# A change to a kernel

A Trainium2 kernel in Tile. Each change is traced through the code before it is run; then its result is given, and at the end why.

## The inputs

The reference program's inputs, by name, type and shape:

~~~text
r_batch_user: int32 [16384, 69]
r_batch_label: int32 [16384, 1]
L0_rec_emb: float32 [100001, 96]
L0_rec_W1: float32 [384, 64]
L0_rec_b1: float32 [64]
L0_rec_a1: float32 [64]
L0_rec_W2: float32 [64, 16]
L0_rec_b2: float32 [16]
L0_rec_W3: float32 [16, 1]
L0_rec_b3: float32 [1]
L0_rec_Wf1: float32 [1056, 200]
L0_rec_bf1: float32 [200]
L0_rec_af1: float32 [200]
L0_rec_Wf2: float32 [200, 80]
L0_rec_bf2: float32 [80]
L0_rec_af2: float32 [80]
L0_rec_Wf3: float32 [80, 1]
L0_rec_bf3: float32 [1]
L0_rec_window: float32 [10, 69]
~~~

## The kernel

This version passes the check below.

~~~python
from contextlib import ExitStack
import numpy as np
import concourse.bass as bass
import concourse.tile as tile
from concourse import mybir
from concourse._compat import with_exitstack
from concourse.masks import make_identity
F32 = mybir.dt.float32
I32 = mybir.dt.int32
U8 = mybir.dt.uint8
AF = mybir.ActivationFunctionType
ALU = mybir.AluOpType
PSUM = bass.MemoryType.PSUM
P = 128
B, F, E, G = 16384, 69, 96, 10
ITEM_NUM = 100000
H1, H2 = 64, 16
D1, D2 = 200, 80
DH = D1 // 2
BLK = 512
NBLK = B // BLK
FM = 64
NTAIL = F - FM
NS = BLK // FM
NMAIN = BLK // NS
NCH = NMAIN + NTAIL
NQ = BLK // P
NT = NCH * 4
NCOL = NT + NQ
NPAIR = NBLK * NCH // 2
S_DICE = float(1.0 / np.sqrt(1.0 + 1e-9))
S_BN = float(1.0 / np.sqrt(1.0 + 1e-5))
POOL_LAG = 9
NIDS = 4
EARLY = 20
CLOSE = 8
ROW_BYTES = 4 * E
SLOT = 3
SP_CHUNKS = [2 * (10 * s + 8) + 1 for s in range(109)]
SP_RING = 4
ACT_CHUNKS = [2 * (8 * s + 11) for s in range(136)]
ACT_RING = 3
ACT_ROWS = 16
ACT_STEPS = -(-P // ACT_ROWS)
SINGLES = SP_CHUNKS + ACT_CHUNKS
NSB = (len(SINGLES) + P - 1) // P
NSEM = 8
RING_BYTES = 4096
def chunk_of(c):
    n, k = divmod(c, NCH)
    if n == NBLK - 1 and k >= EARLY:
        k = NMAIN + k - EARLY if k < EARLY + NTAIL else k - NTAIL
    return n, k
class Pack:
    def __init__(self, **shapes):
        self.places, self.width = {}, 0
        for name, (row, n, m) in shapes.items():
            self.places[name] = slice(row, row + n), slice(self.width, self.width + m)
            self.width += m
    def of(self, tile, name):
        p, c = self.places[name]
        return tile[p, c]
    def fill(self, **values):
        t = np.zeros((P, self.width), np.float32)
        for name, v in values.items():
            p, c = self.places[name]
            t[p, c] = v
        return t
NEAR = Pack(
    W1=(0, E, 4 * H1),
    b1=(E, 1, H1),
    a1=(0, P, 1),
    W2T=(0, H2, 2 * H1),
    W3=(0, H2, 1),
    b2=(0, H2, 1),
    b3=(0, P, 1),
    wtile=(0, P, 2 * G),
)
FAR = Pack(
    wrow=(0, E, NTAIL * G),
    Wf1=(0, E, (G + 1) * D1),
    Wf2=(0, DH, 2 * D2),
    Wf3=(0, D2, 1),
    bf1=(0, DH, 2),
    af1=(0, DH, 2),
    bf2=(0, D2, 1),
    af2=(0, D2, 1),
    bf3=(0, P, 1),
)
@with_exitstack
def rec_kernel(
    ctx: ExitStack,
    tc: tile.TileContext,
    idx0: bass.AP,
    idx: bass.AP,
    emb: bass.AP,
    rows: bass.AP,
    single_rows: bass.AP,
    near: bass.AP,
    far: bass.AP,
    out: bass.AP,
    ring: bass.AP,
):
    nc = tc.nc
    row_bytes = rows.bitcast(U8).rearrange("(o n) k -> o (n k)", o=1)
    const = ctx.enter_context(tc.tile_pool(name="const", bufs=1))
    ipool = ctx.enter_context(tc.tile_pool(name="ipool", bufs=2))
    upool = ctx.enter_context(tc.tile_pool(name="upool", bufs=17))
    tpool = ctx.enter_context(tc.tile_pool(name="tpool", bufs=4))
    ypool = ctx.enter_context(tc.tile_pool(name="ypool", bufs=7))
    rpool = ctx.enter_context(tc.tile_pool(name="rpool", bufs=2))
    bpool = ctx.enter_context(tc.tile_pool(name="bpool", bufs=2))
    xpool = ctx.enter_context(tc.tile_pool(name="xpool", bufs=1))
    def by_field(ap):
        return ap.rearrange("e (s o) -> e s o", o=1).to_broadcast([ap.shape[0], NS, FM])
    ids = {0: const.tile([P, NCOL], I32, name="ids0")}
    nc.sync.dma_start(out=ids[0], in_=idx0)
    def load_ids(n):
        t = ipool.tile([P, NIDS, NCOL], I32, tag="ids", name=f"ids{n}")
        nc.sync.dma_start(out=t.rearrange("p b n -> p (b n)"), in_=idx[(n - 1) // NIDS])
        for k in range(NIDS):
            ids[n + k] = t[:, k, :]
    offsets = const.tile([P, NSB, P], I32, name="offsets")
    nc.sync.dma_start(out=offsets.rearrange("p b r -> p (b r)"), in_=single_rows)
    nc.vector.tensor_scalar(offsets, offsets, 3, None, ALU.mult)
    nc.vector.tensor_scalar(offsets, offsets, 7, None, ALU.logical_shift_left)
    wn = const.tile([P, NEAR.width], F32, name="wn")
    nc.sync.dma_start(out=wn, in_=near)
    wf = const.tile([P, FAR.width], F32, name="wf")
    nc.sync.dma_start(out=wf, in_=far)
    ident = const.tile([P, P], F32, name="ident")
    make_identity(nc, ident)
    w1 = NEAR.of(wn, "W1").rearrange("e (k h) -> e k h", h=H1)
    Cq = const.tile([E + 1, H1], F32, name="Cq")
    nc.vector.tensor_add(Cq[0:E, :], w1[:, 0, :], w1[:, 2, :])
    nc.vector.tensor_copy(Cq[E : E + 1], NEAR.of(wn, "b1"))
    Wp = w1[:, 3, :]
    As = [const.tile([P, NMAIN // 4, H1], F32, name=f"A{i}") for i in range(2)]
    nc.vector.tensor_sub(As[0][0:E, 0, :], w1[:, 1, :], w1[:, 2, :])
    nc.vector.tensor_copy(As[0][0:E, 1:, :], As[0][0:E, 0:1, :].to_broadcast([E, NMAIN // 4 - 1, H1]))
    nc.vector.tensor_copy(As[1][0:E], As[0][0:E])
    A = As[0][0:E, 0, :]
    uTs = [[const.tile([P, 512], F32, name=f"uT{v}_{i}") for i in range(3)] for v in range(4)]
    def ones():
        for i in range(3):
            for v in range(4):
                nc.vector.tensor_copy(
                    uTs[v][i][E:P, :].rearrange("e (s f) -> e s f", f=FM),
                    by_field(ident[E:P, E + v * NS : E + (v + 1) * NS]),
                )
    qTs = []
    for i in range(2):
        t = const.tile([E + 1, BLK], F32, name=f"qT{i}")
        nc.vector.memset(t[E : E + 1, :], 1.0)
        qTs.append(t)
    a1c = NEAR.of(wn, "a1")
    na1c = const.tile([P, 1], F32, name="na1c")
    nc.vector.tensor_scalar(na1c, a1c, -1.0, 1.0, ALU.mult, ALU.add)
    w3 = NEAR.of(wn, "W3")
    w3b = const.tile([H2, E], F32, name="w3b")
    nc.vector.tensor_copy(w3b, w3.to_broadcast([H2, E]))
    b2m = const.tile([H2, P], F32, name="b2m")
    nc.vector.tensor_copy(b2m, NEAR.of(wn, "b2").to_broadcast([H2, P]))
    v2 = const.tile([P, 32], F32, name="v2")
    nc.vector.memset(v2, 0.0)
    vrep = const.tile([P, E], F32, name="vrep")
    bb = const.tile([P, 1], F32, name="bb")
    R = NEAR.of(wn, "wtile")
    wr = FAR.of(wf, "wrow").rearrange("e (f g) -> e f g", g=G)
    wf1 = FAR.of(wf, "Wf1").rearrange("e (k n) -> e k n", n=D1)
    wf2 = FAR.of(wf, "Wf2").rearrange("e (k n) -> e k n", n=D2)
    wf3 = FAR.of(wf, "Wf3")
    bf1c = [FAR.of(wf, "bf1")[:, i : i + 1] for i in range(2)]
    af1c = [FAR.of(wf, "af1")[:, i : i + 1] for i in range(2)]
    bf2c = FAR.of(wf, "bf2")
    af2c = FAR.of(wf, "af2")
    bf3c = FAR.of(wf, "bf3")
    res = const.tile([P, NBLK * NQ], F32, name="res")
    def dice_weights(b, a, name):
        sb, sa, sna = (const.tile(list(b.shape), F32, name=f"{name}_{k}") for k in range(3))
        nc.vector.tensor_scalar_mul(sb, b, S_BN * S_DICE)
        nc.vector.tensor_scalar_mul(sa, a, S_BN)
        nc.vector.tensor_scalar(sna, a, -S_BN, S_BN, ALU.mult, ALU.add)
        return sb, sa, sna
    dice1 = [dice_weights(b, a, f"dice1_{i}") for i, (b, a) in enumerate(zip(bf1c, af1c))]
    dice2 = dice_weights(bf2c, af2c, "dice2")
    with tc.tile_pool(name="prep_ps", bufs=1, space=PSUM) as pps:
        pv = pps.tile([P, E], F32, name="pv")
        nc.tensor.matmul(pv, NEAR.of(wn, "W2T"), w3b, start=True, stop=True)
        nc.vector.tensor_copy(vrep, pv)
        for i in range(2):
            nc.vector.tensor_copy(v2[i * H1 : (i + 1) * H1, i : i + 1], pv[i * H1 : (i + 1) * H1, 0:1])
        pb = pps.tile([P, 1], F32, name="pb")
        nc.tensor.matmul(pb, b2m, w3, start=True, stop=True)
        nc.vector.tensor_add(bb, pb, NEAR.of(wn, "b3"))
    ps_tr = ctx.enter_context(tc.tile_pool(name="ps_tr", bufs=2, space=PSUM))
    ps_h = ctx.enter_context(tc.tile_pool(name="ps_h", bufs=2, space=PSUM))
    ps_x = ctx.enter_context(tc.tile_pool(name="ps_x", bufs=2, space=PSUM))
    ps_acc = ctx.enter_context(tc.tile_pool(name="ps_acc", bufs=1, space=PSUM))
    acc = ps_acc.tile([E, 3, 2, NS, G], F32, tag="acc", name="acc")
    ps_m = ctx.enter_context(tc.tile_pool(name="ps_m", bufs=1, space=PSUM))
    V = const.tile([E, NTAIL, D1], F32, name="V")
    def tail_weights(f):
        nc.vector.tensor_scalar_mul(V[:, f, :], wf1[:, 0, :], wr[:, f, 0:1])
        for g in range(1, G):
            nc.vector.scalar_tensor_tensor(
                V[:, f, :], wf1[:, g, :], wr[:, f, g : g + 1], V[:, f, :], ALU.mult, ALU.add
            )
    def gather(table, dst, index):
        nc.gpsimd.indirect_dma_start(
            out=dst,
            out_offset=None,
            in_=table,
            in_offset=bass.IndirectOffsetOnAxis(ap=index, axis=0),
        )
    places = {}
    class Singles:
        def __init__(self, name, engine, kind, chunks, first, buffers, group):
            self.name, self.engine, self.kind, self.group = name, engine, kind, group
            self.chunks, self.first, self.buffers = chunks, first, buffers
            self.sems = [tc.alloc_semaphore(f"{name}{k}") for k in range(NSEM)]
            self.given = [0] * NSEM
        def load(self, s, start):
            i, stop = self.first + s, min(P, start + self.group)
            _, values = nc.values_load_multi_w_load_instructions(
                offsets[i % P : i % P + 1, i // P, start:stop],
                engines=[self.kind],
                min_val=0,
                max_val=ITEM_NUM * ROW_BYTES,
                skip_runtime_bounds_check_because="offsets of rows of the table",
            )
            self.values = dict(enumerate(values, start))
        def fetch(self, s, start, stop):
            b, k = self.buffers[s % len(self.buffers)], s % NSEM
            for r in range(start, stop):
                if r % self.group == 0:
                    self.load(s, r)
                d = self.engine.dma_start(
                    out=ring[r : r + 1, b], in_=row_bytes[:, bass.ds(self.values[r], ROW_BYTES)]
                ).then_inc(self.sems[k], 16)
                tc.no_tile_sem_insts.add(d.ins.name)
                tc.declare_no_dep(d.ins, group=f"ring{b}", reason="a buffer's readers have waited for its rows")
                fresh.setdefault(b, []).append(d.ins)
            if stop == P:
                for ins in fresh.pop(b):
                    tc.add_to_no_dep_group(f"ring{b}", ins)
                self.given[k] += 16 * P
                places[self.chunks[s]] = b, self.sems[k], self.given[k]
    fresh = {}
    def single(c, t):
        return places.get(c) if t == SLOT else None
    def wait_for_single(c, t):
        if single(c, t):
            nc.tensor.wait_ge(*single(c, t)[1:])
    def read_rows(op, out, u, c, t, other, **how):
        at = single(c, t)
        ins = op(out, ring[:, at[0]].bitcast(F32) if at else u[:, 4 * (c % 2) + t, :], other, **how)
        if at:
            tc.declare_no_dep(ins.ins, group=f"ring{at[0]}", reason="waited for by semaphore")
    def head_gather(n):
        q = bpool.tile([P, NQ, E], F32, tag="q", name=f"q{n}")
        for k in range(NQ):
            gather(emb, q[:, k, :], ids[n][:, NT + k : NT + k + 1])
        return q
    def head_turn(n, q):
        pq = ps_x.tile([E, BLK], F32, tag="x", name=f"pq{n}")
        for k in range(NQ):
            nc.tensor.transpose(pq[:, k * P : (k + 1) * P], q[:, k, :], ident)
        nc.vector.tensor_copy(qTs[n % 2][0:E, 0:BLK], pq)
    def head_rows(n):
        for h in range(2):
            pc = ps_x.tile([P, NMAIN // 8, H1], F32, tag="x", name=f"pc{n}_{h}")
            for k in range(NMAIN // 8):
                x = (h * NMAIN // 8 + k) * 4 * NS
                nc.tensor.matmul(pc[E:P, k, :], qTs[n % 2][:, x : x + 4 * NS], Cq, start=True, stop=True)
            nc.scalar.copy(As[n % 2][E:P, h * NMAIN // 8 : (h + 1) * NMAIN // 8, :], pc[E:P])
    turns = [0] * 4
    def room(k):
        v = k % 4 if k < NMAIN else turns.index(min(turns))
        turns[v] += 1
        return uTs[v][turns[v] % len(uTs[v])]
    def fetch(i, between=None):
        u = upool.tile([P, 8, E], F32, tag="u", name=f"u{i}")
        uT = []
        quT = tpool.tile([E, 2, 512], F32, tag="quT", name=f"quT{i}")
        for j in range(2):
            if j == 1 and between:
                between()
            n, k = chunk_of(2 * i + j)
            ptr = ps_tr.tile([E, 512], F32, tag="tr", name=f"ptr{i}_{j}")
            for t in range(4):
                if single(2 * i + j, t):
                    wait_for_single(2 * i + j, t)
                else:
                    gather(rows, u[:, 4 * j + t, :], ids[n][:, 4 * k + t : 4 * k + t + 1])
                read_rows(nc.tensor.transpose, ptr[:, t * P : (t + 1) * P], u, 2 * i + j, t, ident)
            uT.append(room(k))
            nc.vector.tensor_copy(uT[j][0:E], ptr)
            q = qTs[n % 2][0:E]
            if k < NMAIN:
                nc.vector.tensor_tensor(
                    quT[:, j, :].rearrange("e (s f) -> e s f", f=FM),
                    ptr.rearrange("e (s f) -> e s f", f=FM),
                    by_field(q[:, k * NS : (k + 1) * NS]),
                    ALU.mult,
                )
            else:
                nc.vector.tensor_tensor(quT[:, j, :], ptr, q[:, 0:BLK], ALU.mult)
        return u, uT, quT
    def hidden(i, uT, quT):
        ph = ps_h.tile([P, 512], F32, tag="h", name=f"ph{i}")
        places = [chunk_of(2 * i + j) for j in range(2)]
        sums = [ph[j * H1 : (j + 1) * H1, :] for j in range(2)]
        for (n, k), p in zip(places, sums):
            if k >= NMAIN:
                nc.tensor.matmul(p, Cq, qTs[n % 2], start=True, stop=False)
        for j, ((n, k), p) in enumerate(zip(places, sums)):
            if k < NMAIN:
                nc.tensor.matmul(p, As[n % 2][:, k // 4, :], uT[j], start=True, stop=False)
            else:
                nc.tensor.matmul(p, A, uT[j][0:E], start=False, stop=False)
        for j, p in enumerate(sums):
            nc.tensor.matmul(p, Wp, quT[:, j, :], start=False, stop=True)
        y = ypool.tile([P, 512], F32, tag="y", name=f"y{i}")
        nc.scalar.activation(y, ph, AF.Sigmoid, scale=S_DICE)
        gates[i] = ph
        ys[i] = y
    def product(i):
        ph, y = gates.pop(i), ys[i]
        nc.vector.scalar_tensor_tensor(y, y, na1c, ph, ALU.mult, ALU.mult)
        nc.vector.scalar_tensor_tensor(y, ph, a1c, y, ALU.mult, ALU.add)
    def attend_rows(b, n):
        pr = ps_x.tile([P, 512], F32, tag="x", name=f"prow{b}")[0 : 32 * n]
        for k in range(n):
            nc.tensor.matmul(pr[32 * k : 32 * (k + 1), :], v2, ys[b + k], start=True, stop=True)
        row = rpool.tile([P, 512], F32, tag="row", name=f"row{b}")[0 : 32 * n]
        nc.scalar.copy(row, pr)
        bands[b] = row
    def attend_tail(i, j, y, uT):
        n, k = chunk_of(2 * i + j)
        pa = ps_x.tile([E, 512], F32, tag="x", name=f"pa{i}_{j}")
        nc.tensor.matmul(pa, vrep[j * H1 : (j + 1) * H1, :], y[j * H1 : (j + 1) * H1, :], start=True, stop=True)
        nc.vector.scalar_tensor_tensor(pres[n][:, k - NMAIN, :], pa, bb[0:E], uT[j][0:E], ALU.add, ALU.mult)
    def turn_band(b, n):
        row = bands.pop(b)
        pt = ps_x.tile([P, 4, n, 32], F32, tag="x", name=f"patt{b}")
        for t in range(4):
            nc.tensor.transpose(
                pt[:, t].rearrange("p k j -> p (k j)"), row[:, t * P : (t + 1) * P], ident[0 : 32 * n, 0 : 32 * n]
            )
        turned[b] = pt
    def weigh(b, n):
        pt = turned.pop(b)
        rw = rpool.tile([P, 16, 2, 2 * G], F32, tag="rw", name=f"rw{b}")[:, 0 : 4 * n]
        for j in range(2):
            nc.vector.scalar_tensor_tensor(
                rw[:, :, j, :],
                pt.rearrange("p t k j -> p (t k) j")[:, :, j : j + 1].to_broadcast([P, 4 * n, 2 * G]),
                bb,
                R.rearrange("p (o g) -> p o g", o=1).to_broadcast([P, 4 * n, 2 * G]),
                ALU.add,
                ALU.mult,
            )
        for k in range(n):
            rws[b + k] = rw[:, k::n]
            ys.pop(b + k)
    def pool_sums(i):
        u, rw = us.pop(i), rws.pop(i)
        todo = [(j, *chunk_of(2 * i + j)) for j in range(2)]
        todo = [(j, n, k) for j, n, k in todo if k < NMAIN]
        if not todo:
            return
        pa = acc[:, i % 3]
        for j, n, k in todo:
            for t in range(4):
                read_rows(
                    nc.tensor.matmul,
                    pa[:, j, 2 * t : 2 * t + 2, :].rearrange("e n g -> e (n g)"),
                    u,
                    2 * i + j,
                    t,
                    rw[:, t, j, :],
                    start=True,
                    stop=True,
                )
        accs[i] = pa, todo
    def pool_copy(i):
        if i not in accs:
            return
        pa, todo = accs.pop(i)
        if len(todo) == 2:
            _, n, k = todo[0]
            nc.vector.tensor_copy(
                pooled[n][:, :, k * NS : (k + 2) * NS].rearrange("e g s -> e s g"),
                pa.rearrange("e j s g -> e (j s) g"),
            )
        else:
            j, n, k = todo[0]
            nc.vector.tensor_copy(
                pooled[n][:, :, k * NS : (k + 1) * NS].rearrange("e g s -> e s g"), pa[:, j]
            )
    def dice(x, g, p, b, weights):
        sb, sa, sna = weights
        nc.scalar.activation(g, p, AF.Sigmoid, bias=sb, scale=S_BN * S_DICE)
        nc.scalar.activation(g, g, AF.Identity, bias=sa, scale=sna)
        nc.vector.scalar_tensor_tensor(x, p, b, g, ALU.add, ALU.mult)
    KTOP = G + 1 + NTAIL
    def top1(n, cols, h, part, p1):
        if part == 0:
            banks, tag = (ps_h, "h") if n == NBLK - 1 and cols.start >= BLK // 2 and h == 1 else (ps_m, "m")
            p1 = banks.tile([DH, BLK], F32, tag=tag, name=f"p1_{n}_{h}_{cols.start}")[:, cols]
        for k in range(part * KTOP // 4, (part + 1) * KTOP // 4):
            if k < NTAIL:
                w, x = V[:, k], pres[n][:, k, cols]
            elif k == NTAIL:
                w, x = wf1[:, G], qTs[n % 2][0:E, cols]
            else:
                w, x = wf1[:, k - NTAIL - 1], pooled[n][:, k - NTAIL - 1, cols]
            nc.tensor.matmul(p1, w[:, h * DH : (h + 1) * DH], x, start=(k == 0), stop=(k == KTOP - 1))
        if part < 3:
            return p1
        g1 = xpool.tile([DH, BLK], F32, tag="g1", name=f"g1_{n}_{h}_{cols.start}")[:, cols]
        dice(x1s[n][:, h, cols], g1, p1, bf1c[h], dice1[h])
    def top2(n, cols):
        x2 = xpool.tile([D2, BLK], F32, tag="x2", name=f"x2_{n}_{cols.start}")[:, cols]
        g2 = xpool.tile([DH, BLK], F32, tag="g1", name=f"g2_{n}_{cols.start}")[0:D2, cols]
        p2 = ps_m.tile([D2, BLK], F32, tag="m", name=f"p2_{n}_{cols.start}")[:, cols]
        for i in range(2):
            nc.tensor.matmul(p2, wf2[:, i, :], x1s[n][:, i, cols], start=(i == 0), stop=(i == 1))
        dice(x2, g2, p2, bf2c, dice2)
        return x2
    def top3(n, cols, x2):
        k0, k1 = cols.start // P, cols.stop // P
        p3 = ps_m.tile([P, k1 - k0], F32, tag="m", name=f"p3_{n}_{cols.start}")
        for k in range(k1 - k0):
            nc.tensor.matmul(p3[:, k : k + 1], x2[:, k * P : (k + 1) * P], wf3, start=True, stop=True)
        nc.vector.tensor_scalar(res[:, n * NQ + k0 : n * NQ + k1], p3, bf3c, None, ALU.add)
    def store(n):
        p4 = ps_x.tile([n, P], F32, tag="x", name="p4")
        nc.tensor.transpose(p4, res[:, 0:n], ident)
        r = ypool.tile([P, 512], F32, tag="y", name="r")[0:n, 0:P]
        nc.vector.tensor_copy(r, p4)
        nc.sync.dma_start(out=out[0 : n * P].rearrange("(m p) o -> m (p o)", p=P), in_=r)
    def top3_last(x2):
        p3 = ps_m.tile([1, P], F32, tag="m", name="p3_last")
        nc.tensor.matmul(p3, wf3, x2, start=True, stop=True)
        r = ypool.tile([P, 512], F32, tag="y", name="r1")[0:1, 0:P]
        nc.vector.tensor_scalar(r, p3, bf3c[0:1], None, ALU.add)
        nc.sync.dma_start(out=out[B - P :].rearrange("p o -> o p"), in_=r)
    pooled, pres, x1s, x2s, qs, us, hs, ys, bands, rws, p1s, gates, turned, accs = ({} for _ in range(14))
    def top_steps(n, cols):
        def half(h, part):
            if n not in x1s:
                x1s[n] = xpool.tile([DH, 2, BLK], F32, tag="x1", name=f"x1_{n}")
            p1s[n] = top1(n, cols, h, part, p1s.get(n))
        steps = [lambda h=h, part=part: half(h, part) for h in range(2) for part in range(4)]
        steps.append(lambda: x2s.__setitem__(n, top2(n, cols)))
        if n * BLK + cols.stop < B:
            steps.append(lambda: top3(n, cols, x2s.pop(n)))
        else:
            steps.append(lambda: top3_last(x2s.pop(n)))
        return steps
    def rows_of(b, n):
        return lambda: attend_rows(b, n)
    def spread_of(b, n):
        def work():
            turn_band(b, n)
            weigh(b, n)
        return work
    def pool_of(k):
        def work():
            pool_sums(k)
            pool_copy(k)
        return work
    def hidden_of(k):
        def work():
            hidden(k, *hs[k])
            product(k)
        return work
    def sums_of(k):
        return lambda: hidden(k, *hs[k])
    def product_of(k):
        return lambda: product(k)
    def tails_of(k):
        def work():
            uT = hs.pop(k)[0]
            for j in range(2):
                if chunk_of(2 * k + j)[1] >= NMAIN:
                    attend_tail(k, j, ys[k], uT)
        return work
    def fetch_of(k, between=()):
        def work():
            for j in range(2):
                n = chunk_of(2 * k + j)[0]
                if n not in pooled:
                    pooled[n] = bpool.tile([E, G, BLK], F32, tag="pooled", name=f"pooled{n}")
                    pres[n] = xpool.tile([E, NTAIL, BLK], F32, tag="pre", name=f"pre{n}")
            u, uT, quT = fetch(k, lambda: [w() for w in between])
            us[k], hs[k] = u, (uT, quT)
        return work
    plan = {}
    def at(step, *work):
        plan.setdefault(step, []).extend(work)
    by_sync = Singles("sp", nc.sync, mybir.EngineType.SP, SP_CHUNKS, 0, range(SP_RING), 32)
    for s, m in enumerate(SP_CHUNKS):
        at(max(0, m // 2 - 6), lambda s=s: by_sync.fetch(s, 0, P))
    by_scalar = Singles(
        "act",
        nc.scalar,
        mybir.EngineType.Activation,
        ACT_CHUNKS,
        len(SP_CHUNKS),
        range(SP_RING, SP_RING + ACT_RING),
        2 * ACT_ROWS,
    )
    turn = {}
    for s, m in enumerate(ACT_CHUNKS):
        for k in range(ACT_STEPS):
            turn.setdefault(m // 2 - 2 - ACT_STEPS + k, []).append((s, k * ACT_ROWS, min(P, (k + 1) * ACT_ROWS)))
    def scalar_rows(i):
        for s, start, stop in turn.get(i, []):
            by_scalar.fetch(s, start, stop)
    c = NPAIR - CLOSE
    e = c - CLOSE
    for i in range(e):
        if i >= 7 and i % 4 == 3 and i < e - 1:
            at(i, rows_of(i - 7, 4))
        if i >= 4:
            at(i, tails_of(i - 4))
        if i >= 8 and i % 4 == 0:
            at(i, lambda b=i - 8: turn_band(b, 4))
        if i >= 2:
            at(i, sums_of(i - 2))
        at(i, lambda i=i: scalar_rows(i))
        pools = [] if i < POOL_LAG else [i - POOL_LAG]
        if i == e - 2:
            pools.append(i - POOL_LAG + 1)
        elif i == e - 1:
            pools = [i - POOL_LAG + 1]
        at(i, *[lambda k=k: pool_sums(k) for k in pools])
        if i >= 3:
            at(i, product_of(i - 3))
        at(i, *[lambda k=k: pool_copy(k) for k in ([] if i <= POOL_LAG else [i - POOL_LAG - 1, i - POOL_LAG][: 1 + (i == e - 1)])])
        if i == e - 2:
            at(i, rows_of(c - 16, 4))
        elif i == e - 1:
            at(i, lambda: turn_band(c - 16, 4))
        at(i, fetch_of(i))
        if i >= 8 and i % 4 == 0:
            at(i, lambda b=i - 8: weigh(b, 4))
        elif i == e - 1:
            at(i, lambda: weigh(c - 16, 4))
    at(e, product_of(e - 3), lambda: pool_copy(e - POOL_LAG), tails_of(e - 4))
    for i in range(e, c):
        if (i - 3) % 4 == 3:
            at(i, rows_of(i - 6, 4))
        at(i, tails_of(i - 3))
        if (i - 4) % 4 == 3:
            at(i, spread_of(i - 7, 4))
        at(i, hidden_of(i - 2), lambda i=i: scalar_rows(i))
        for k in {0: (-16, -15), 1: (-14,), 2: (-13,), 3: (-12, -11), 4: (-10, -9), 7: (-8, -7)}.get(i - e, ()):
            at(i, pool_of(c + k))
        at(i, fetch_of(i))
    at(c, pool_of(c - 6), pool_of(c - 5), tails_of(c - 3), hidden_of(c - 2), fetch_of(c))
    at(c + 1, tails_of(c - 2), hidden_of(c - 1), fetch_of(c + 1))
    at(c + 2, rows_of(c - 4, 4), tails_of(c - 1), hidden_of(c), spread_of(c - 4, 4), pool_of(c - 4), fetch_of(c + 2))
    at(c + 3, pool_of(c - 3), pool_of(c - 2), hidden_of(c + 1), fetch_of(c + 3, [hidden_of(c + 2)]))
    at(c + 4, pool_of(c - 1), fetch_of(c + 4, [hidden_of(c + 3)]))
    at(c + 5, rows_of(c, 4), spread_of(c, 4), pool_of(c), fetch_of(c + 5, [hidden_of(c + 4)]))
    at(c + 6, pool_of(c + 1), pool_of(c + 2), fetch_of(c + 6, [hidden_of(c + 5)]))
    at(c + 7, pool_of(c + 3), rows_of(c + 4, 2), fetch_of(c + 7, [spread_of(c + 4, 2), hidden_of(c + 6)]))
    for n in range(NBLK):
        first, end = n * NCH // 2, ((n + 1) * NCH - 1) // 2
        if n > 0:
            if n % NIDS == 1:
                at(max(0, first - 50), lambda n=n: load_ids(n))
            at(first - 14, lambda n=n: qs.__setitem__(n, head_gather(n)))
            at(first - 11, lambda n=n: head_turn(n, qs.pop(n)))
            at(first - 9, lambda n=n: head_rows(n))
        if n < NBLK - 2:
            for s, work in enumerate(top_steps(n, slice(0, BLK))):
                at(end + POOL_LAG + 4 + s, work)
        elif n == NBLK - 2:
            for s, work in enumerate(top_steps(n, slice(0, BLK))):
                at(end + POOL_LAG + 1 + s // 2, work)
    for f in range(NTAIL):
        at(2 + 2 * f, lambda f=f: tail_weights(f))
    quarter = [top_steps(NBLK - 1, slice(r * P, (r + 1) * P)) for r in range(NQ)]
    for s, step in enumerate([1, 1, 1, 2, 2, 2, 2, 3, 3, 3]):
        at(c - 8 + step, quarter[0][s])
    for s, step in enumerate([5, 5, 5, 5, 6, 6, 6, 6, 7, 9]):
        at(c - 8 + step, quarter[1][s])
    d = NPAIR
    at(d, pool_of(c + 4), hidden_of(c + 7), pool_of(c + 5), *quarter[2][0:4], rows_of(c + 6, 2), quarter[2][4])
    at(d, spread_of(c + 6, 2), *quarter[2][5:8], pool_of(c + 6), quarter[2][8], pool_of(c + 7))
    at(d, quarter[2][9], quarter[3][0], lambda: store(B // P - 1), *quarter[3][1:])
    with tc.manual_schedule():
        qs[0] = head_gather(0)
        head_turn(0, qs.pop(0))
        head_rows(0)
        ones()
        for i in range(NPAIR + 1):
            for work in plan.pop(i, []):
                work()
    assert not plan
def kernel(**inputs):
    import concourse.bacc as bacc
    from concourse.bass_utils import run_bass_kernel_spmd
    x = {k.removeprefix("L0_rec_").removeprefix("r_"): np.asarray(v) for k, v in inputs.items()}
    user = x["batch_user"].reshape(NBLK, BLK, F)
    main = user[:, :, :FM].reshape(NBLK, NMAIN * 4, P).transpose(0, 2, 1)
    tail = user[:, :, FM:].reshape(NBLK, NQ, P, NTAIL).transpose(0, 2, 3, 1).reshape(NBLK, P, NTAIL * NQ)
    labels = x["batch_label"].reshape(NBLK, NQ, P).transpose(0, 2, 1)
    window = x["window"]
    wtile = np.zeros((2, FM, 2, G), np.float32)
    for n in range(2):
        wtile[n, :, n, :] = window[:, :FM].T
    ids = np.concatenate([main, tail, labels], axis=2)
    groups = np.concatenate([ids[1:], ids[:1]], axis=0).reshape(-1, NIDS, P, NCOL)
    def side_by_side(a, n):
        return a.reshape(n, -1, a.shape[1]).transpose(1, 0, 2).reshape(-1, n * a.shape[1])
    singles = np.zeros((P, NSB, P), np.int32)
    for s, m in enumerate(SINGLES):
        n, k = chunk_of(m)
        singles[s % P, s // P] = ids[n][:, 4 * k + SLOT]
    arrays = {
        "idx0": ids[0],
        "idx": groups.transpose(0, 2, 1, 3).reshape(-1, P, NIDS * NCOL),
        "emb": x["emb"],
        "rows": np.concatenate([x["emb"][:ITEM_NUM], np.zeros((1, E), np.float32)], axis=0),
        "single_rows": singles.reshape(P, -1),
        "near": NEAR.fill(
            W1=side_by_side(x["W1"], 4),
            b1=x["b1"],
            a1=np.tile(x["a1"], 2)[:, None],
            W2T=np.tile(x["W2"].T, 2),
            W3=x["W3"],
            b2=x["b2"][:, None],
            b3=x["b3"],
            wtile=wtile.reshape(P, 2 * G),
        ),
        "far": FAR.fill(
            wrow=window[:, FM:].T.reshape(-1),
            Wf1=side_by_side(x["Wf1"], G + 1),
            Wf2=side_by_side(x["Wf2"], 2),
            Wf3=x["Wf3"],
            bf1=x["bf1"].reshape(2, DH).T,
            af1=x["af1"].reshape(2, DH).T,
            bf2=x["bf2"][:, None],
            af2=x["af2"][:, None],
            bf3=x["bf3"],
        ),
    }
    arrays = {f"in_{k}": np.ascontiguousarray(v) for k, v in arrays.items()}
    nc = bacc.Bacc("TRN2", target_bir_lowering=False, num_devices=1, dynamic_dma_scratch_size=RING_BYTES)
    args = [
        nc.dram_tensor(k, v.shape, mybir.dt.from_np(v.dtype), kind="ExternalInput").ap() for k, v in arrays.items()
    ]
    out = nc.dram_tensor("out_0", (B, 1), F32, kind="ExternalOutput").ap()
    ring = nc.alloc_sbuf_tensor("ring", [P, SP_RING + ACT_RING, ROW_BYTES], U8).ap()
    with tile.TileContext(nc) as tc:
        rec_kernel(tc, *args, out, ring)
    r = run_bass_kernel_spmd(nc, [arrays], core_ids=[0])
    return r.results[0]["out_0"]
~~~

## The check

Each version is built for the chip and then run in the instruction-level simulator with its race detector on. The run must end, and the outputs must be finite and agree with the reference within bounds. A version can fail by a data race, a semaphore race, a deadlock, NaN or inf, wrong values, a read of memory that it has not written, or a refusal by the build. The simulator fills memory that was never written with NaN and refuses most reads of bytes that still belong to an earlier tile. Tile gives a tile its slot at its first write; tiles of one tag take their slots in the order in which the code first writes them, while other ready work may be reordered; a deadlock over slots is found when the kernel is built. The race detector takes semaphore waits and drains, with what follows from them, as order. Queue order serves between TensorE's matmuls and transposes, except in the row-tile case below; on another engine it does not order a compute instruction's write after an earlier compute instruction's read, whatever the distance. It also counts as data races, when nothing orders them, two engines on one PSUM bank and 32-partition quadrant, reads included; two matmuls from different row tiles of one tiling mode into one bank and quadrant; and two Pool instructions in which different Q7 cores both read or both write the same 16 partitions, the cores being counted from each operand's start partition. A wait on an engine's compute instruction covers its earlier compute instructions. Most reads of SBUF or PSUM bytes last written under another tensor's name are refused, padding included.

## Change 1, to the kernel above

~~~diff
--- before.py
+++ after.py
@@ -30,7 +30,7 @@
 NPAIR = NBLK * NCH // 2
 S_DICE = float(1.0 / np.sqrt(1.0 + 1e-9))
 S_BN = float(1.0 / np.sqrt(1.0 + 1e-5))
-POOL_LAG = 9
+POOL_LAG = 10
 NIDS = 4
 EARLY = 20
 CLOSE = 8
@@ -46,10 +46,16 @@
 NSB = (len(SINGLES) + P - 1) // P
 NSEM = 8
 RING_BYTES = 4096
+TAIL_AT = [48 + 5 * f for f in range(NTAIL)]
 def chunk_of(c):
     n, k = divmod(c, NCH)
-    if n == NBLK - 1 and k >= EARLY:
-        k = NMAIN + k - EARLY if k < EARLY + NTAIL else k - NTAIL
+    if n == NBLK - 1:
+        if k >= EARLY:
+            k = NMAIN + k - EARLY if k < EARLY + NTAIL else k - NTAIL
+    elif k in TAIL_AT:
+        k = NMAIN + TAIL_AT.index(k)
+    else:
+        k -= sum(at < k for at in TAIL_AT)
     return n, k
 class Pack:
     def __init__(self, **shapes):
@@ -193,12 +199,15 @@
         pb = pps.tile([P, 1], F32, name="pb")
         nc.tensor.matmul(pb, b2m, w3, start=True, stop=True)
         nc.vector.tensor_add(bb, pb, NEAR.of(wn, "b3"))
-    ps_tr = ctx.enter_context(tc.tile_pool(name="ps_tr", bufs=2, space=PSUM))
+    ps_tr = ctx.enter_context(tc.tile_pool(name="ps_tr", bufs=4, space=PSUM))
     ps_h = ctx.enter_context(tc.tile_pool(name="ps_h", bufs=2, space=PSUM))
-    ps_x = ctx.enter_context(tc.tile_pool(name="ps_x", bufs=2, space=PSUM))
+    ps_x = ctx.enter_context(tc.tile_pool(name="ps_x", bufs=1, space=PSUM))
     ps_acc = ctx.enter_context(tc.tile_pool(name="ps_acc", bufs=1, space=PSUM))
-    acc = ps_acc.tile([E, 3, 2, NS, G], F32, tag="acc", name="acc")
-    ps_m = ctx.enter_context(tc.tile_pool(name="ps_m", bufs=1, space=PSUM))
+    shared = ps_acc.tile([P, 512], F32, tag="shared", name="shared")
+    sets = shared[0:E, 0:320].rearrange("e (k j s g) -> e k j s g", k=2, j=2, g=G)
+    def place(b, n):
+        start = 320 + 32 * (b // 4 % 5) + 8 * (b % 4)
+        return shared[:, start : start + 8 * n].rearrange("p (t k j) -> p t k j", t=4, j=2)
     V = const.tile([E, NTAIL, D1], F32, name="V")
     def tail_weights(f):
         nc.vector.tensor_scalar_mul(V[:, f, :], wf1[:, 0, :], wr[:, f, 0:1])
@@ -267,8 +276,8 @@
         for k in range(NQ):
             nc.tensor.transpose(pq[:, k * P : (k + 1) * P], q[:, k, :], ident)
         nc.vector.tensor_copy(qTs[n % 2][0:E, 0:BLK], pq)
-    def head_rows(n):
-        for h in range(2):
+    def head_rows(n, halves=(0, 1)):
+        for h in halves:
             pc = ps_x.tile([P, NMAIN // 8, H1], F32, tag="x", name=f"pc{n}_{h}")
             for k in range(NMAIN // 8):
                 x = (h * NMAIN // 8 + k) * 4 * NS
@@ -329,28 +338,17 @@
         ph, y = gates.pop(i), ys[i]
         nc.vector.scalar_tensor_tensor(y, y, na1c, ph, ALU.mult, ALU.mult)
         nc.vector.scalar_tensor_tensor(y, ph, a1c, y, ALU.mult, ALU.add)
-    def attend_rows(b, n):
-        pr = ps_x.tile([P, 512], F32, tag="x", name=f"prow{b}")[0 : 32 * n]
-        for k in range(n):
-            nc.tensor.matmul(pr[32 * k : 32 * (k + 1), :], v2, ys[b + k], start=True, stop=True)
-        row = rpool.tile([P, 512], F32, tag="row", name=f"row{b}")[0 : 32 * n]
-        nc.scalar.copy(row, pr)
-        bands[b] = row
+    def attend(i, b, n):
+        out = place(b, n)
+        for t in range(4):
+            nc.tensor.matmul(out[:, t, i - b, :], ys[i][:, t * P : (t + 1) * P], v2[:, 0:2], start=True, stop=True)
     def attend_tail(i, j, y, uT):
         n, k = chunk_of(2 * i + j)
         pa = ps_x.tile([E, 512], F32, tag="x", name=f"pa{i}_{j}")
         nc.tensor.matmul(pa, vrep[j * H1 : (j + 1) * H1, :], y[j * H1 : (j + 1) * H1, :], start=True, stop=True)
         nc.vector.scalar_tensor_tensor(pres[n][:, k - NMAIN, :], pa, bb[0:E], uT[j][0:E], ALU.add, ALU.mult)
-    def turn_band(b, n):
-        row = bands.pop(b)
-        pt = ps_x.tile([P, 4, n, 32], F32, tag="x", name=f"patt{b}")
-        for t in range(4):
-            nc.tensor.transpose(
-                pt[:, t].rearrange("p k j -> p (k j)"), row[:, t * P : (t + 1) * P], ident[0 : 32 * n, 0 : 32 * n]
-            )
-        turned[b] = pt
     def weigh(b, n):
-        pt = turned.pop(b)
+        pt = place(b, n)
         rw = rpool.tile([P, 16, 2, 2 * G], F32, tag="rw", name=f"rw{b}")[:, 0 : 4 * n]
         for j in range(2):
             nc.vector.scalar_tensor_tensor(
@@ -370,7 +368,7 @@
         todo = [(j, n, k) for j, n, k in todo if k < NMAIN]
         if not todo:
             return
-        pa = acc[:, i % 3]
+        pa = sets[:, i % 2]
         for j, n, k in todo:
             for t in range(4):
                 read_rows(
@@ -407,7 +405,7 @@
     KTOP = G + 1 + NTAIL
     def top1(n, cols, h, part, p1):
         if part == 0:
-            banks, tag = (ps_h, "h") if n == NBLK - 1 and cols.start >= BLK // 2 and h == 1 else (ps_m, "m")
+            banks, tag = (ps_tr, "tr") if n == NBLK - 1 and h == 1 else (ps_x, "x")
             p1 = banks.tile([DH, BLK], F32, tag=tag, name=f"p1_{n}_{h}_{cols.start}")[:, cols]
         for k in range(part * KTOP // 4, (part + 1) * KTOP // 4):
             if k < NTAIL:
@@ -424,30 +422,30 @@
     def top2(n, cols):
         x2 = xpool.tile([D2, BLK], F32, tag="x2", name=f"x2_{n}_{cols.start}")[:, cols]
         g2 = xpool.tile([DH, BLK], F32, tag="g1", name=f"g2_{n}_{cols.start}")[0:D2, cols]
-        p2 = ps_m.tile([D2, BLK], F32, tag="m", name=f"p2_{n}_{cols.start}")[:, cols]
+        p2 = ps_x.tile([D2, BLK], F32, tag="x", name=f"p2_{n}_{cols.start}")[:, cols]
         for i in range(2):
             nc.tensor.matmul(p2, wf2[:, i, :], x1s[n][:, i, cols], start=(i == 0), stop=(i == 1))
         dice(x2, g2, p2, bf2c, dice2)
         return x2
     def top3(n, cols, x2):
         k0, k1 = cols.start // P, cols.stop // P
-        p3 = ps_m.tile([P, k1 - k0], F32, tag="m", name=f"p3_{n}_{cols.start}")
+        p3 = shared[:, 480 + NQ * (n % 2) + k0 : 480 + NQ * (n % 2) + k1]
         for k in range(k1 - k0):
             nc.tensor.matmul(p3[:, k : k + 1], x2[:, k * P : (k + 1) * P], wf3, start=True, stop=True)
         nc.vector.tensor_scalar(res[:, n * NQ + k0 : n * NQ + k1], p3, bf3c, None, ALU.add)
     def store(n):
-        p4 = ps_x.tile([n, P], F32, tag="x", name="p4")
+        p4 = ps_tr.tile([n, P], F32, tag="tr", name="p4")
         nc.tensor.transpose(p4, res[:, 0:n], ident)
         r = ypool.tile([P, 512], F32, tag="y", name="r")[0:n, 0:P]
         nc.vector.tensor_copy(r, p4)
         nc.sync.dma_start(out=out[0 : n * P].rearrange("(m p) o -> m (p o)", p=P), in_=r)
     def top3_last(x2):
-        p3 = ps_m.tile([1, P], F32, tag="m", name="p3_last")
+        p3 = ps_x.tile([1, P], F32, tag="x", name="p3_last")
         nc.tensor.matmul(p3, wf3, x2, start=True, stop=True)
         r = ypool.tile([P, 512], F32, tag="y", name="r1")[0:1, 0:P]
         nc.vector.tensor_scalar(r, p3, bf3c[0:1], None, ALU.add)
         nc.sync.dma_start(out=out[B - P :].rearrange("p o -> o p"), in_=r)
-    pooled, pres, x1s, x2s, qs, us, hs, ys, bands, rws, p1s, gates, turned, accs = ({} for _ in range(14))
+    pooled, pres, x1s, x2s, qs, us, hs, ys, rws, p1s, gates, accs = ({} for _ in range(12))
     def top_steps(n, cols):
         def half(h, part):
             if n not in x1s:
@@ -461,12 +459,12 @@
             steps.append(lambda: top3_last(x2s.pop(n)))
         return steps
     def rows_of(b, n):
-        return lambda: attend_rows(b, n)
+        def work():
+            for k in range(n):
+                attend(b + k, b, n)
+        return work
     def spread_of(b, n):
-        def work():
-            turn_band(b, n)
-            weigh(b, n)
-        return work
+        return lambda: weigh(b, n)
     def pool_of(k):
         def work():
             pool_sums(k)
@@ -523,34 +521,30 @@
     c = NPAIR - CLOSE
     e = c - CLOSE
     for i in range(e):
-        if i >= 7 and i % 4 == 3 and i < e - 1:
-            at(i, rows_of(i - 7, 4))
         if i >= 4:
             at(i, tails_of(i - 4))
-        if i >= 8 and i % 4 == 0:
-            at(i, lambda b=i - 8: turn_band(b, 4))
         if i >= 2:
             at(i, sums_of(i - 2))
         at(i, lambda i=i: scalar_rows(i))
-        pools = [] if i < POOL_LAG else [i - POOL_LAG]
-        if i == e - 2:
-            pools.append(i - POOL_LAG + 1)
-        elif i == e - 1:
-            pools = [i - POOL_LAG + 1]
-        at(i, *[lambda k=k: pool_sums(k) for k in pools])
+        for k in [i - 5] if i < e - 1 else [i - 5, i - 4]:
+            if k >= 0:
+                at(i, lambda k=k: attend(k, k - k % 4, 4))
         if i >= 3:
             at(i, product_of(i - 3))
-        at(i, *[lambda k=k: pool_copy(k) for k in ([] if i <= POOL_LAG else [i - POOL_LAG - 1, i - POOL_LAG][: 1 + (i == e - 1)])])
-        if i == e - 2:
-            at(i, rows_of(c - 16, 4))
+        if i < e - 2:
+            if i >= POOL_LAG:
+                at(i, lambda k=i - POOL_LAG: pool_sums(k))
+            if i > POOL_LAG:
+                at(i, lambda k=i - POOL_LAG - 1: pool_copy(k))
+        else:
+            for k in {2: (-13, -12), 1: (-11, -10)}[e - i]:
+                at(i, lambda k=k: pool_copy(e + k), lambda k=k: pool_sums(e + k + 1))
+        at(i, fetch_of(i))
+        if i >= 9 and (i - 9) % 4 == 0:
+            at(i, lambda b=i - 9: weigh(b, 4))
         elif i == e - 1:
-            at(i, lambda: turn_band(c - 16, 4))
-        at(i, fetch_of(i))
-        if i >= 8 and i % 4 == 0:
-            at(i, lambda b=i - 8: weigh(b, 4))
-        elif i == e - 1:
-            at(i, lambda: weigh(c - 16, 4))
-    at(e, product_of(e - 3), lambda: pool_copy(e - POOL_LAG), tails_of(e - 4))
+            at(i, lambda: weigh(e - 8, 4))
+    at(e, product_of(e - 3), lambda: pool_copy(e - 9), tails_of(e - 4))
     for i in range(e, c):
         if (i - 3) % 4 == 3:
             at(i, rows_of(i - 6, 4))
@@ -574,15 +568,14 @@
         if n > 0:
             if n % NIDS == 1:
                 at(max(0, first - 50), lambda n=n: load_ids(n))
-            at(first - 14, lambda n=n: qs.__setitem__(n, head_gather(n)))
-            at(first - 11, lambda n=n: head_turn(n, qs.pop(n)))
-            at(first - 9, lambda n=n: head_rows(n))
-        if n < NBLK - 2:
-            for s, work in enumerate(top_steps(n, slice(0, BLK))):
-                at(end + POOL_LAG + 4 + s, work)
-        elif n == NBLK - 2:
-            for s, work in enumerate(top_steps(n, slice(0, BLK))):
-                at(end + POOL_LAG + 1 + s // 2, work)
+            at(first - 16, lambda n=n: qs.__setitem__(n, head_gather(n)))
+            at(first - 13, lambda n=n: head_turn(n, qs.pop(n)))
+            at(first - 11, lambda n=n: head_rows(n, [0]))
+            at(first - 9, lambda n=n: head_rows(n, [1]))
+        steps = [12, 12, 13, 13, 15, 15, 16, 16, 18, 20] if n < NBLK - 2 else [12, 12, 12, 12, 13, 13, 13, 13, 18, 19]
+        if n < NBLK - 1:
+            for step, work in zip(steps, top_steps(n, slice(0, BLK))):
+                at(end + step, work)
     for f in range(NTAIL):
         at(2 + 2 * f, lambda f=f: tail_weights(f))
     quarter = [top_steps(NBLK - 1, slice(r * P, (r + 1) * P)) for r in range(NQ)]
~~~

### Trace

1. The hunks in order.
- `POOL_LAG` 9 to 10; `TAIL_AT` = 48, 53, 58, 63, 68; `chunk_of` interleaves tails in blocks 0..30.
- PSUM: `ps_tr` 4, `ps_x` 1, `ps_m` gone, `acc` replaced by one bank `shared` (pooling sets, `place`, later `p3`).
- `head_rows` takes halves.
- `attend` writes `place(b, n)`; `attend_rows` and `turn_band` go; `weigh` reads `shared`.
- `pool_sums` uses two sets.
- `p1` goes to `ps_x`, or `ps_tr` for h=1 of the last block; `p2` and `p3_last` to `ps_x`; `p3` to `shared`; `p4` to `ps_tr`.
- The main-loop plan, head steps and top steps are re-timed.

2. PSUM space. 4 + 2 + 1 + 1 = 8 banks, which is all there are; `prep_ps` closes before these pools open. `sets` is 2·2·8·10 = 320 columns. `place` peaks at 320 + 128 + 24 + 8 = 480. `p3` spans 480..487. Nothing overlaps inside the 512.

3. Do groups in `shared` destroy each other? Every matmul there is `start=True, stop=True`. The Trainium skill (PSUM) says `first_mm` clears bits and not data, so finished neighbours keep their values and no open accumulation exists to lose. TensorE writes against VectorE reads fall under one tile name, so Tile serializes them per bank. The contractions are 128 rows (attend, pooling) and 80 rows (top3), all starting at partition 0, so no two different row tiles meet there.

4. `chunk_of`. Position 49 gives 48, position 67 gives 67 - 4 = 63, position 68 gives tail 4. All 64 mains and 5 tails appear. `pool_copy` with two mains writes `k * NS : (k + 2) * NS` under one n; can a pair straddle blocks or skip a k? The last position, 68, is a tail, so a straddling pair has one main at most. Two adjacent mains have consecutive k. The host builds `singles` from the same function.

5. `room`: can a tail's `uT` be rewritten before `tails_of` at step i+4? That needs three more turns of its v among the next seven chunks. Block 0: turns are 12 each, tail 48 takes v=0 (13), then mains give 14, 13, 13, 13; tail 53 takes v=1, then v=2, v=3, v=0. Successive tails take different v, and at most seven mains hit one v twice. Two turns leave the third buffer intact. In block 31 the five consecutive tails revisit a v only from first to fifth, and three mains at most add one. `hidden` reads at i+2, sooner still. Closed.

6. Attention. `attend(k)` runs at k+5 and `product(k)` at k+3. Output is y columns by `v2[:, 0:2]`, shape [128, 2], in layout (t k j); `weigh` flattens (t k) and `rw[:, k::n]` picks the t values of pair k. Group 0: attends at steps 5..8, weigh at 9, `pool_sums(0)` at 10. Last main trip, 1087: attends 1082 and 1083, then `weigh(1080)`; `weigh(1076)` was at 1085. `rows_of(1084, 4)` follows at 1090. At the end, `place(1100, 2)` begins at 320 and `place(1102, 2)` at 336, disjoint. `y` is last read at k+5, within 7 slots.

7. Pooling sets. At step i, `pool_sums(i-10)` then `pool_copy(i-11)`. Sums of k reuse the set of k-2, copied at step k+9. At 1085: sums 1075, copy 1074. At 1086: copy 1075, sums 1076, copy 1076, sums 1077. At 1087: copy 1077, sums 1078, copy 1078, sums 1079. At 1088 copy 1079 comes before `pool_of(1080)`. None is skipped or doubled. The `rw` group of b is last read at b+13 and its slot returns at b+17.

8. The ring. ACT fetch s begins at step 8s+1; the buffer's previous user is pair 8s-13, pooled at 8s-3 under lag 10. SP fetch s is at 10s+2; its previous user is pooled at 10s-22. Readers still precede the rewrite in the code, and the dependency declarations are untouched. The 17 `u` slots cover ten or eleven live pairs.

9. One `ps_x` slot: is another `x` tile first written while `p1` is half summed? That would be a cycle. For n<30, h=0 spans end+12 to end+13 and h=1 spans end+15 to end+16. In steps +13 and +16 only `tails_of` could intervene, for pairs end+9 and end+12, near positions 18 and 24 of the next block, below 48. Heads of block n+2 fall at about end+22 to +26. For n=30, where block 31's tails come at 20, each half stays in one step: 1081 and 1082. `p2` follows at 1087 and the tails lie at 1083..1085.

10. Last block. Quarter 0 holds `p1` h=0 from 1089 to 1090; `tails_of(1087)` has only mains, and the rows now use `shared`. Its h=1 tile takes a `ps_tr` slot from 1090 to 1091, when `fetch(1091)` needs two of the remaining three. Quarter 1 keeps each half inside a step. At step d, `quarter[3][0]` holds `ps_x` while `store` runs, but `p4` is in `ps_tr`. Closed.

11. Row tiles in the one `ps_x` bank: `attend_tail` uses contraction rows 0..63 or 64..127. Each tile is read out by VectorE before the slot is released, so that release orders the next matmul after the earlier one.

12. Single-buffered SBUF tiles. `pre` of block 31 is first written at 1083; block 30's `top1` last reads `pre` at 1082. Elsewhere the next tail step is near end+28 against reads through end+15. `qTs[n % 2]` is rewritten at first(n)-13; block n-2 reads it in top1 part 1, near first(n)-20. The last pooled copy of a block is by end+11 and pooled reads begin at end+12. `x1` of block 31 is written from 1090, after `top2(30)` at 1087.

13. Weighing. No fault followed from any place. The riskiest access is `p1` in the single `ps_x` slot across steps, closed by the list `[12, 12, 13, 13, 15, 15, 16, 16, 18, 20]` against `TAIL_AT` and by the separate list for n=30. Next is the crowded `shared` bank, closed by its one tile name and single-matmul groups. The forecast is a pass.

Verdict before the run: it passes the check (chance of passing: 86 in 100).

### Result

The version passed the check. It also gave the right result on a Trainium2 chip.

## Why change 1 passed

A near version deadlocked:

~~~text
DeadlockException: Deadlock detected!
Tile pre31_163132 (needed by I-165379, InstTensorScalarPtr from kernel.py::349) is waiting for a slot of tag 'pre' of pool 'xpool' (bufs=1); all of that tag's slots are held by pre30_158108.
Tile p1_30_1_0_165523 (needed by I-165524, InstMatmult from kernel.py::417) is waiting for a slot of tag 'x' of pool 'ps_x' (bufs=1); all of that tag's slots are held by pa1079_1_165377.
[cut]
~~~

From that version to this one:

~~~diff
--- before.py
+++ after.py
@@ -435,5 +435,5 @@
         nc.vector.tensor_scalar(res[:, n * NQ + k0 : n * NQ + k1], p3, bf3c, None, ALU.add)
     def store(n):
-        p4 = ps_x.tile([n, P], F32, tag="x", name="p4")
+        p4 = ps_tr.tile([n, P], F32, tag="tr", name="p4")
         nc.tensor.transpose(p4, res[:, 0:n], ident)
         r = ypool.tile([P, 512], F32, tag="y", name="r")[0:n, 0:P]
@@ -573,5 +573,5 @@
             at(first - 11, lambda n=n: head_rows(n, [0]))
             at(first - 9, lambda n=n: head_rows(n, [1]))
-        steps = [12, 12, 13, 13, 15, 15, 16, 16, 18, 20] if n < NBLK - 2 else [12, 12, 13, 13, 14, 14, 14, 14, 18, 19]
+        steps = [12, 12, 13, 13, 15, 15, 16, 16, 18, 20] if n < NBLK - 2 else [12, 12, 12, 12, 13, 13, 13, 13, 18, 19]
         if n < NBLK - 1:
             for step, work in zip(steps, top_steps(n, slice(0, BLK))):
~~~

The easiest place to break is the single `ps_x` slot, now shared by `p1` and `pa`, meeting the single `pre` slot at the end of block 30. There `end` is 1069, and block 31's five tails lie in pairs 1079 to 1081, so `tails_of(1079)` runs at step 1083. The line that keeps it right is `[12, 12, 12, 12, 13, 13, 13, 13, 18, 19]`: both halves of `top1(30)` finish their matmuls at steps 1081 and 1082, before 1083.

The near version had `[12, 12, 13, 13, 14, 14, 14, 14, 18, 19]`, which put all of h=1 at 1083, where the plan lists `tails_of` first. `pa1079_1` took `x`; its reader had to write `pre31`, which waited for `pre30`; the matmuls into `p1_30_1_0`, which still had to read `pre30`, waited for `x`. The printed part of the message names these two waits.

`p4` moved to `ps_tr` as well. In `ps_x` it would fall between `quarter[3][0]` and the rest of that half, which holds the slot; likely a second cycle, but the printed part of the message does not name it and no run of that change alone is shown.

The rule, from the text of the check and the message: slots go at first write in code order, and a cycle is refused at build. In the earlier kernel `p1` of block 30 used `ps_m`, away from `pa`.

The trace in hindsight. The forecast was right. Steps 9 and 12 decided it: the halves at 1081 and 1082, `pre` of block 31 first written at 1083, and block 30's last read of `pre` at 1082. Step 10 also closed the `p4` place.

Step 6 is false in "y is last read at k+5": in the closing groups `rows_of(1084, 4)` runs at 1090, so `ys[1084]` is read at k+6. The seven `y` slots still suffice, since pair 1091 writes at 1093. Step 7 is also too general in "its slot returns at b+17": `weigh(1080)` runs at 1087 and rewrites the slot of group 1072 at b+15. That is still after the group's last read, `pool_sums(1075)` at 1085.

The pass settles the bank sharing in `shared` and the slot order for the checker; the chip run separately gave right values.

To carry over. When accumulating tiles and short-lived tiles are merged into one PSUM slot, list by step who first writes that slot, and check whether a tile's reader needs another single slot whose release waits on the next user of the first.
